# A change to a kernel

A Trainium2 kernel in raw Bass. Each change is traced through the code before it is run; then its result is given, and at the end why.

## The inputs

The reference program's inputs, by name, type and shape:

~~~text
L0_attn_x: float32 [4, 1024, 128]
L0_attn_wq: float32 [128, 128]
L0_attn_wk: float32 [128, 128]
L0_attn_wv: float32 [128, 128]
L0_attn_wo: float32 [128, 128]
L0_attn_bo: float32 [128]
L0_attn_cw1: float32 [16, 32, 1]
L0_attn_cb1: float32 [16, 32]
L0_attn_cw2: float32 [16, 32, 32]
L0_attn_cb2: float32 [16, 32]
L0_attn_cw3: float32 [16, 1, 32]
L0_attn_cb3: float32 [16, 1]
L0_ffn_router_w: float32 [8, 128]
L0_ffn_w1: float32 [8, 128, 512]
L0_ffn_b1: float32 [8, 512]
L0_ffn_w2: float32 [8, 512, 128]
L0_ffn_b2: float32 [8, 128]
L1_attn_Wqkv: float32 [384, 128]
L1_attn_Wout: float32 [128, 128]
L1_attn_alpha: float32 [16, 4]
L1_attn_beta: float32 [16, 4]
L1_ffn_Wqkv: float32 [6, 128, 3072]
L1_ffn_q_scale: float32 [6, 64]
L1_ffn_k_scale: float32 [6, 64]
L1_ffn_Wo: float32 [6, 1024, 128]
L1_ffn_ln_g: float32 [6, 128]
L1_ffn_ln_b: float32 [6, 128]
L1_ffn_W1: float32 [6, 128, 682]
L1_ffn_b1: float32 [6, 682]
L1_ffn_W2: float32 [6, 341, 128]
L1_ffn_b2: float32 [6, 128]
~~~

## The kernel

This version passes the check below. Parts that the changes do not touch are left out, as marked.

~~~python
from contextlib import ExitStack, contextmanager
import numpy as np
import concourse.bass as bass
from concourse import mybir
F32 = mybir.dt.float32
BF16 = mybir.dt.bfloat16
I32 = mybir.dt.int32
ALU = mybir.AluOpType
ACT = mybir.ActivationFunctionType
AX = mybir.AxisListType
P = 128
D = 128
BATCH = 4
SEQ = 1024
NT = BATCH * SEQ // P
# ... lines 16 to 81 left out
def local_attention_stage(nc, y_all, const, dram):
    H, DH, WIN = 16, 8, 7
    PAD = WIN // 2
    WH = WIN * H
    with ExitStack() as ctx:
        def sb(name, shape, dt=F32):
            return ctx.enter_context(nc.sbuf_tensor("a_" + name, shape, dt))
# ... lines 89 to 96 left out
        xin = sb("xin", [P, TB, D])
        xt = sb("xt", [P, SEQ])
        qt = sb("qt", [P, SEQ])
        kt = sb("kt", [P, SEQ + 2 * PAD])
# ... lines 101 to 103 left out
        smax = sb("smax", [P, TB, H])
# ... lines 105 to 128 left out
        xin_ready, xt_turned, xt_ready, q_done, qkv_ready, prod_ready, prod_used, sc_done = (
            sem(s) for s in ("xin_ready", "xt_turned", "xt_ready", "q_done", "qkv_ready", "prod_ready", "prod_used", "sc_done"))
        sc_ready, sub_ready, exp_ready, fw_ready, fw_turned, fwt_ready, spread_done, out_done, stored = (
            sem(s) for s in ("sc_ready", "sub_ready", "exp_ready", "fw_ready", "fw_turned", "fwt_ready", "spread_done", "out_done", "stored"))
        conn_dram = nc.dram_tensor("a_conn_scratch", (WIN, H), F32, kind="Internal").ap()
        with nc.Block() as block:
# ... lines 135 to 194 left out
            def _(eng):
# ... lines 196 to 201 left out
                with eng.Fori(0, BATCH) as b:
                    eng.wait_ge(xt_turned, b + 1)
                    eng.activation(xt[:, :], pa[:].rearrange("p a b -> p (a b)"), ACT.Copy).then_inc(xt_ready, 1)
                    for k, (dst, ps) in enumerate(((qt[:, :], pb), (kt[:, PAD:PAD + SEQ], pc), (vt[:, PAD:PAD + SEQ], pd))):
                        eng.wait_ge(q_done, 3 * b + k + 1)
                        eng.activation(dst, ps[:].rearrange("p a b -> p (a b)"), ACT.Copy,
                                       scale=(float(1.0 / np.float32(np.sqrt(DH))) if k == 0 else 1.0)).then_inc(qkv_ready, 1)
# ... lines 209 to 290 left out
def experts_stage(nc, y_all, const, dram):
    E, HID = 8, 512
    CAP = max(1, int(SEQ * 2.0 / E) + 1)
    HC = HID // P
    with ExitStack() as ctx:
        def sb(name, shape, dt=F32):
            return ctx.enter_context(nc.sbuf_tensor("b_" + name, shape, dt))
# ... lines 298 to 300 left out
        ones = sb("ones", [P, P])
        before = sb("before", [P, P])
        xin = [sb(f"xin{k}", [P, D]) for k in range(2)]
        xt = sb("xt", [P, NT * P])
        score = sb("score", [P, BATCH, E, TB])
        smax = sb("smax", [P, NT])
# ... lines 307 to 317 left out
        total = sb("total", [P, BATCH * E, TB])
        room = sb("room", [P, BATCH * E])
        carry = sb("carry", [P, BATCH * E, TB])
        gates = sb("gates", [P, BATCH * E, TB])
        w1 = [sb(f"w1_{k}", [P, HID]) for k in range(2)]
        w2 = [sb(f"w2_{k}", [P, HC, D]) for k in range(2)]
        b1 = [sb(f"b1_{k}", [P, HC]) for k in range(2)]
# ... lines 325 to 328 left out
        py = [ctx.enter_context(nc.psum_tensor(f"b_py{k}", [P, 4, D], F32)) for k in range(2)]
        pm = [ctx.enter_context(nc.psum_tensor(f"b_pm{k}", [P, 512], F32)) for k in range(2)]
        c_in, ones_ready, xin_ready, turned, xt_ready, routed, logit_ready = (
            sem(s) for s in ("c_in", "ones_ready", "xin_ready", "turned", "xt_ready", "routed", "logit_ready"))
        sub_ready, exp_ready, count_ready, total_ready, eq_ready, rank_ready, ranks_read = (
# ... lines 334 to 342 left out
        with nc.Block() as block:
# ... lines 344 to 425 left out
            def _(eng):
# ... lines 427 to 487 left out
                def step(b, e, m, u, n):
                    eng.wait_ge(w_in[u], (n + 1) * (16 * W_DMAS))
                    for half in range(2):
# ... lines 491 to 494 left out
                        gate = gates[:, bass.ds(m, 1), tiles].rearrange("p a t -> p (a t)").unsqueeze(2).broadcast_to((P, 4, D))
# ... lines 496 to 502 left out
def fourier_attention_stage(nc, y_all, const, dram):
    H, DH = 16, 8
# ... lines 505 to 509 left out
    with ExitStack() as ctx:
        def sb(name, shape, dt=F32):
            return ctx.enter_context(nc.sbuf_tensor("c_" + name, shape, dt))
# ... lines 513 to 521 left out
        xin = sb("xin", [P, TB, D])
# ... lines 523 to 558 left out
        xin_ready, turned, xt_ready, qkv_done, qkv_ready, hi_ready = (
            sem(s) for s in ("xin_ready", "turned", "xt_ready", "qkv_done", "qkv_ready", "hi_ready"))
# ... lines 561 to 573 left out
        with nc.Block() as block:
            @block.sync
            def _(eng):
# ... lines 577 to 590 left out
                with eng.Fori(0, BATCH) as b:
# ... lines 592 to 596 left out
                    for r in range(PARTS):
                        eng.dma_start(qp[8 * r:8 * r + 8, :, :], q_dram[Q_PART[r]].rearrange("(h d) t -> d h t", d=DH)).then_inc(placed, 16)
                        eng.dma_start(kp[8 * r:8 * r + 8, :, :], k_dram[K_PART[r]].rearrange("(h d) t -> d h t", d=DH)).then_inc(placed, 16)
# ... lines 600 to 613 left out
            def _(eng):
# ... lines 615 to 619 left out
                with eng.Fori(0, BATCH) as b:
                    eng.wait_ge(xin_ready, b + 1)
# ... lines 622 to 635 left out
                    def body(g, G, maxima):
                        live = g is not None
# ... lines 638 to 703 left out
            def _(eng):
                eng.wait_ge(f_done, 1)
                eng.activation(kf[:, :], flat(ps[:, 0:2, :]), ACT.Copy).then_inc(f_ready, 1)
                eng.drain()
                eng.activation(kparts[:, 0, :], kf[:, :], ACT.Copy).then_inc(hi_ready, 1)
                eng.wait_ge(zeroed, 1)
                with eng.Fori(0, BATCH) as b:
                    eng.wait_ge(turned, b + 1)
                    eng.activation(xt[:, :], flat(ps[:, 0:2, :]), ACT.Copy).then_inc(xt_ready, 1)
                    for k, (dst, parts) in enumerate(((qf, qparts), (kf, kparts))):
# ... lines 714 to 717 left out
                        eng.activation(dst[:, :], flat(ps[:, 2 + 2 * k:4 + 2 * k, :]), ACT.Copy,
                                       scale=(float(DH) ** -0.5 if k == 0 else 1.0)).then_inc(qkv_ready, 1)
                        eng.drain()
                        eng.activation(parts[:, 0, :], dst[:, :], ACT.Copy).then_inc(hi_ready, 1)
# ... lines 722 to 726 left out
                    def body(g, G, maxima):
                        if g is not None:
                            eng.wait_ge(pv_done, G * N2)
                            eng.activation(vg[:, :, :, 0:DH + 1].rearrange("p t h d -> p t h d"),
                                           ve[:, :, bass.ds(g * GROUP, GROUP), :], ACT.Copy).then_inc(vg_ready, 1)
                            for c in range(N2):
# ... lines 733 to 736 left out
                                eng.activation(pt[c % 4][:, 0:width], ps[:, S2B[c % 4], 0:width], ACT.Exp).then_inc(exp_done, 1)
                    groups(eng, b, body)
                    eng.wait_ge(on_turned, b + 1)
                    eng.activation(ont[:, :], flat(ps[:, 0:2, :]), ACT.Copy).then_inc(ont_ready, 1)
            @block.vector
            def _(eng):
# ... lines 743 to 750 left out
                eng.sem_inc(parts_ready, 1)
                with eng.Fori(0, BATCH) as b:
                    rows = y_all[:, bass.ds(b * TB, TB), :]
                    eng.tensor_copy(xin[:], rows).then_inc(xin_ready, 1)
                    split(qparts, qf, 2 * b + 2)
                    split(kparts, kf, 2 * b + 3)
                    eng.sem_inc(parts_ready, 1)
                    def body(g, G, maxima):
                        live = g is not None
                        for c in range(max(N1 if maxima else 0, N2 + LAG if live else 0)):
                            if maxima and c < N1:
                                hh, (qt, k0, nk, diag) = c // len(S1), S1[c % len(S1)]
                                eng.wait_ge(s1_ready, (G + 1) * N1 + c + 1)
                                eng.tensor_reduce(mx[:, hh, qt, k0 // 512:k0 // 512 + 1], ps[:, S1B[c % 2], 0:nk], AX.X, ALU.max).then_inc(mx_done, 1)
# ... lines 765 to 777 left out
                        if maxima:
                            eng.drain()
                            late = mx[:, :, 4:TB, :]
                            eng.tensor_tensor(late[:, :, :, 0], late[:, :, :, 0], late[:, :, :, 1], ALU.max)
                            eng.drain()
                            eng.tensor_scalar(negm[:, :].rearrange("p (h t) -> p h t", t=TB), mx[:, :, :, 0], -1.0, None, ALU.mult).then_inc(negm_ready, 1)
                            eng.wait_ge(m_turned, G + 2)
                            turned_m = ps[0:GROUP * TB, MB, 0:P]
                            if live:
# ... lines 787 to 794 left out
                    eng.tensor_scalar(rows, ps[:, 2:4, :].rearrange("p a (t d) -> p (a t) d", d=D), 1.0, None, ALU.mult)
                    eng.drain().then_inc(batch_done, 1)
def local_transformer_stage(nc, y_store, x_store, const, dram, x_parked):
    LAYERS, HEADS, DH, WIN = 6, 16, 64, 32
    INNER = HEADS * DH
    FF = int(D * 4 * 2 / 3)
# ... lines 801 to 806 stand in the diff
            return ctx.enter_context(nc.sbuf_tensor("d_" + name, shape, dt))
        sem = ctx.enter_context(stage_semaphores(nc, "d"))
        ident, neg_half = const["ident"], const["neg_half"]
        y_all = token_rows(y_store)
        xs, x1s = x_store, y_store
        wqkv = sb("wqkv", [P, 2, 3 * INNER])
        wo = sb("wo", [P, INNER // P, D])
        w1 = sb("w1", [P, 2 * FF])
        w2 = sb("w2", [P, 3, D])
        xin = [sb(f"xin{p}", [P, P]) for p in range(2)]
        b1 = sb("b1", [P, 2, 6])
        b2 = sb("b2", [P, 2, 1])
        ln_gb = sb("ln_gb", [P, 2, 2])
        qk_scale_rows = sb("qk_scale_rows", [P, 2, 2, DH])
        rot = sb("rot", [P, 2, 2, 2, TB, DH])
        mask = sb("mask", [P, TB, 2 * WIN], BF16)
        ident_b = sb("ident_b", [P, P], BF16)
        keep = sb("keep", [P, TB])
        center = sb("center", [P, P])
        ones = sb("ones", [P, P])
        mean_col = sb("mean_col", [P, 1])
        table_probe = sb("table_probe", [P, 1])
        qk_raw = sb("qk_raw", [P, 2, HEADS, DH])
        qk_sq = sb("qk_sq", [P, 2, HEADS, DH])
        qk_part = [sb(f"qk_part{p}", [P, 2, HEADS, DH]) for p in range(2)]
        qk_swap = sb("qk_swap", [P, 2, HEADS, DH])
        sq_sum = sb("sq_sum", [P, 2 * HEADS])
# ... lines 834 to 849 stand in the diff
        cx = sb("cx", [P, FB])
        cx_sq = sb("cx_sq", [P, FB])
        var_eps = sb("var_eps", [P, 2])
        rstd = sb("rstd", [P, 2])
        rstd_diag = sb("rstd_diag", [P, 2, P])
        xn = sb("xn", [P, FB])
        gate = sb("gate", [P, 3, FB])
        hid = sb("hid", [P, 3, FB])
        ring = [ctx.enter_context(nc.psum_tensor(f"d_ring{k}", [P, 512], F32)) for k in range(3)]
        sp = ctx.enter_context(nc.psum_tensor("d_sp", [P, 2, 8, 2 * WIN], F32))
        op = ctx.enter_context(nc.psum_tensor("d_op", [P, 8, P], F32))
        ff = ctx.enter_context(nc.psum_tensor("d_ff", [P, 2, FB], F32))
        def ff_bank(c):
            return (op[:, 0:4, :].rearrange("p c t -> p (c t)"), op[:, 4:8, :].rearrange("p c t -> p (c t)"), ff[:].rearrange("p a t -> p (a t)"))[c]
# ... lines 864 to 866 left out
        passed, kcarry = sem("passed"), sem("kcarry")
        wo_in, w1_in, w2_in, xin_ready = sem("wo_in"), sem("w1_in"), sem("w2_in"), sem("xin_ready")
        qk_ready, v_ready, t_ready, sq_ready = sem("qk_ready"), sem("v_ready"), sem("t_ready"), sem("sq_ready")
        qk_evac, v_evac, t_evac, cos_done = sem("qk_evac"), sem("v_evac"), sem("t_evac"), sem("cos_done")
        ss_ready, rn_ready, swap_ready, rope_ready = sem("ss_ready"), sem("rn_ready"), sem("swap_ready"), sem("rope_ready")
        s_ready, sub_ready, exp_ready, blocks_ready = sem("s_ready"), sem("sub_ready"), sem("exp_ready"), sem("blocks_ready")
        v_carried, pv_ready, ot_ready, added = sem("v_carried"), sem("pv_ready"), sem("ot_ready"), sem("added")
        rec_ready, pn_ready, band_ready = sem("rec_ready"), sem("pn_ready"), sem("band_ready")
        wo_ready, x1_ready, c_ready, csq_ready, cx_ready, var_done = (
            sem(s) for s in ("wo_ready", "x1_ready", "c_ready", "csq_ready", "cx_ready", "var_done"))
        ve_ready, diag_ready, bc_ready, xn_ready, w1_ready = (
            sem(s) for s in ("ve_ready", "diag_ready", "bc_ready", "xn_ready", "w1_ready"))
        gelu_ready, hid_ready, w2_ready, x2_ready = sem("gelu_ready"), sem("hid_ready"), sem("w2_ready"), sem("x2_ready")
        def layer(n):
            return n // NT
        def parity(n):
            return (n // NT) % 2
        def column(n):
            i = n % NT
            return i * P + i // TB
        def run(eng, slot, layer_start=None, half_way=None):
# ... lines 888 to 911 left out
        with nc.Block() as block:
            @block.sync
            def _(eng):
                for dst, src in ((mask, "d_mask"), (ident_b, "ident_b"), (center, "d_center"), (keep, "d_keep"), (mean_col, "d_mean_col")):
                    eng.dma_start(dst[:], dram[src]).then_inc(tab_in, 16)
                def load(layer, par):
                    one, to = bass.ds(layer, 1), bass.ds(par, 1)
                    eng.dma_start(qk_scale_rows[:].rearrange("p a b d -> p (a b d)"),
                                  dram["d_qk_scale"][one].broadcast_to((P, 4 * DH))).then_inc(rot_in, 16)
                    eng.dma_start(rot[:, to].rearrange("p l a c t d -> p (l a c t d)"), dram["rot_base"].rearrange("p a c t d -> p (a c t d)")).then_inc(rot_in, 16)
                    eng.dma_start(wqkv[:, to, :].rearrange("p l n -> p (l n)"), dram["L1_ffn_Wqkv"][one].rearrange("l d n -> (l d) n")).then_inc(weights_in, 16)
                    eng.dma_start(b1[:, to, :].rearrange("p l c -> p (l c)"), dram["d_b1"][one].rearrange("l p c -> (l p) c")).then_inc(weights_in, 16)
                    eng.dma_start(b2[:, to, :].rearrange("p l c -> p (l c)"), dram["d_b2"][one].rearrange("l p c -> (l p) c")).then_inc(weights_in, 16)
                    eng.dma_start(ln_gb[:, to, :].rearrange("p l c -> p (l c)"), dram["d_ln_gb"][one].rearrange("l p c -> (l p) c")).then_inc(weights_in, 16)
                def load_wo(l):
                    eng.dma_start(wo[:, :, :], dram["L1_ffn_Wo"][bass.ds(l, 1)].rearrange("l (c p) n -> p (l c) n", p=P)).then_inc(wo_in, 16)
                def load_w1(l):
                    eng.dma_start(w1[:, :], dram["L1_ffn_W1"][bass.ds(l, 1)].rearrange("l d n -> (l d) n")).then_inc(w1_in, 16)
                def load_w2(l):
                    one = bass.ds(l, 1)
                    eng.dma_start(w2[:, 0:2, :], dram["L1_ffn_W2"][one, 0:256].rearrange("l (c p) n -> p (l c) n", p=P)).then_inc(w2_in, 16)
                    eng.dma_start(w2[0:FF - 256, 2, :], dram["L1_ffn_W2"][one, 256:FF].rearrange("l p n -> (l p) n")).then_inc(w2_in, 16)
                load(0, 0)
                load_wo(0)
                load_w1(0)
# ... lines 937 to 961 stand in the diff
                    pairs(0, 2, l)
                    eng.wait_ge(wo_ready, (NT // 2) * l)
                    load_wo(l)
                    pairs(2, 3, l)
                    eng.wait_ge(w1_ready, 3 * (NT // 2) * l)
                    load_w1(l)
                    eng.wait_ge(w2_ready, (NT // 2) * l)
                    load_w2(l)
                    if more:
                        eng.wait_ge(x2_ready, (NT // 2) * l)
                        load(l + 1, (l + 1) % 2)
                    pairs(3, 16, l)
# ... lines 974 to 981 stand in the diff
                    eng.wait_ge(tmp_dve, 2 * (b + 1))
                    eng.dma_start(x_store[:, b * SEQ:(b + 1) * SEQ], x_parked[:, b * SEQ:(b + 1) * SEQ]).then_inc(tab_in, 16)
                eng.wait_ge(tab_in, 16 * 9)
                eng.wait_ge(weights_in, 16 * 4 * LAYERS)
            @block.tensor
            def _(eng):
                eng.wait_ge(tab_in, 80)
                for g in range(8):
# ... lines 990 to 992 left out
                    bank = (ring[0][:, :], ring[1][:, :], ff_bank(0), ff_bank(1))[g % 4]
# ... lines 994 to 998 left out
                def layer_start(l):
                    eng.wait_ge(weights_in, (l + 1) * (16 * 4))
                    eng.sem_inc(passed, 1)
                def slot(n, u, k, live):
                    p = u
                    a, s, f, g = live(0), live(1), live(2), live(3)
                    odd, even, late = u == 1 and live(5), u == 0 and live(6), u == 1 and live(7)
                    def qk(c):
                        if c == 1 and f:
                            eng.wait_ge(v_evac, 2 * (n - 1))
# ... lines 1009 to 1012 left out
                    def turn(c):
# ... lines 1014 to 1017 left out
                        elif c == 0 and f:
                            eng.wait_ge(v_evac, 2 * (n - 1))
# ... lines 1020 to 1027 left out
                    def values(c):
                        eng.wait_ge(t_evac, 4 * (n - 1) + 2 * (c + 1))
                        eng.matmul(ring[2 - c][:, :], xin[1 - p][:, :], wqkv[:, bass.ds(par_v, 1), (4 + c) * 512:(5 + c) * 512].rearrange("p l n -> p (l n)"),
                                   start=True, stop=True).then_inc(v_ready, 1)
                    def scores():
# ... lines 1033 to 1040 left out
                        for j in range(8):
                            for o in range(2):
                                r = slice(64 * o, 64 * o + 64)
                                for w in range(4):
                                    mm = eng.matmul(sp[32 * w:32 * w + 32, o, j, :], qt[r, j, 32 * w:32 * w + 32],
                                                    kt[r, j, 32 * w:32 * w + 2 * WIN],
                                                    start=False, stop=True, skip_group_check=True, tile_position=(64 * o, 32 * w))
                        mm.then_inc(s_ready, 1)
                    def attended():
                        eng.wait_ge(band_ready, 128 * (n - 2))
                        eng.wait_ge(ot_ready, n - 3)
                        eng.wait_ge(v_carried, 16 * (n - 3))
                        def place(h):
                            return 64 * (h % 2), 8 * (h % 2) + h // 2
                        for h in range(HEADS):
                            r, at = place(h)
                            eng.matmul(op[r:r + 64, h // 2, :].rearrange("p (w t) -> p w t", t=WIN), v_sb[1 - p][:, h * DH:(h + 1) * DH], band[1 - p][:, :, at, :],
# ... lines 1058 to 1064 stand in the diff
                    if a:
                        par = eng.snap(parity(n))
                        eng.wait_ge(xin_ready, n + 1)
                        qk(0)
                        qk(1)
# ... lines 1070 to 1086 stand in the diff
                        if live(7):
                            eng.wait_ge(x2_ready, k - 2)
                        for c in range(8):
# ... lines 1090 to 1111 stand in the diff
                        for t in range(2):
                            mm = eng.matmul(ff[:, 0, t:t + 1], cx_sq[:, t * P:(t + 1) * P], mean_col[:, :], start=True, stop=True, skip_group_check=True)
                        mm.then_inc(var_done, 1)
                    if even:
                        eng.wait_ge(w1_in, (layer(n - 6) + 1) * 16)
# ... lines 1117 to 1123 stand in the diff
                                                start=True, stop=True, skip_group_check=True)
                            mm.then_inc(w1_ready, 1)
                run(eng, slot, layer_start)
                for g in range(8):
# ... lines 1128 to 1136 left out
            def _(eng):
                for g in range(8):
                    eng.wait_ge(begun, g + 1)
                    bank = (ring[0][:, :], ring[1][:, :], ff_bank(0), ff_bank(1))[g % 4]
                    at = (g // 2) * (SEQ + 1) + (g % 2) * 512
                    eng.activation(xs[0:64, at:at + 512], bank[0:64, :], ACT.Copy).then_inc(begun_act, 1)
                eng.wait_ge(begun_act, 8)
                eng.wait_ge(begun_dve, 8)
                eng.activation(xin[0][:, :], xs[:, 0:P], ACT.Copy).then_inc(xin_ready, 1)
                def layer_start(l):
                    eng.wait_ge(weights_in, (l + 1) * (16 * 4))
                    eng.sem_inc(passed, 1)
# ... lines 1149 to 1155 stand in the diff
                            eng.wait_ge(cos_done, n)
                        eng.wait_ge(qk_ready, 4 * n + c + 1)
                        eng.activation(qk_raw[:, c // 2, 8 * (c % 2):8 * (c % 2) + 8, :].rearrange("p h d -> p (h d)"),
                                       ring[c % 3][:, :], ACT.Copy).then_inc(qk_evac, 1)
                    def square(which):
                        eng.wait_ge(qk_evac, 4 * n + 2 * which + 2)
                        if s:
                            eng.wait_ge(ss_ready, n)
                        eng.activation(qk_sq[:, which].rearrange("p h d -> p (h d)"), qk_raw[:, which].rearrange("p h d -> p (h d)"),
                                       ACT.Square).then_inc(sq_ready, 1)
                    def turned(c):
# ... lines 1167 to 1172 left out
                        eng.activation((qt[:, :, :], kt[:, :, WIN:])[c % 2][:, 4 * half:4 * half + 4, :], src, ACT.Copy).then_inc(t_evac, 1)
                    def attended():
                        eng.wait_ge(pv_ready, n - 2)
                        if live(4) and u == 1:
                            eng.wait_ge(wo_ready, k - 1)
# ... lines 1178 to 1188 stand in the diff
                            if c == 0 and g:
# ... lines 1190 to 1213 stand in the diff
                    if odd:
# ... lines 1215 to 1235 stand in the diff
                        eng.wait_ge(ended, g - 1)
                    at = (g // 2) * (SEQ + 1) + (g % 2) * 512
                    if g == 0:
                        eng.wait_ge(x2_ready, TILES // 2)
                    eng.activation(qk_part[g % 2][0:64].rearrange("p a h d -> p (a h d)")[:, 0:512], xs[0:64, at:at + 512], ACT.Copy).then_inc(tmp_act, 1)
                    if g % 2 == 0:
                        eng.wait_ge(ended, g + 1)
                        eng.activation(y_all[:, 4 * g:4 * g + 4, :], ring[0][:, :].rearrange("p (t d) -> p t d", d=D), ACT.Copy).then_inc(ended_act, 1)
                eng.wait_ge(ended_act, 4)
            @block.vector
            def _(eng):
                eng.memset(ones[:, :], 1.0)
                eng.memset(xs[64:128, 0:4 * (SEQ + 1)].rearrange("p (b c) -> p b c", b=4)[:, :, 0:1], 0.0)
                for g in range(8):
                    eng.wait_ge(begun, g + 1)
                    bank = (ring[0][:, :], ring[1][:, :], ff_bank(0), ff_bank(1))[g % 4]
                    at = (g // 2) * (SEQ + 1) + (g % 2) * 512
                    eng.tensor_copy(xs[64:128, at + 1:at + 513], bank[64:128, :]).then_inc(begun_dve, 1)
                eng.memset(x1s[64:128, 0:4 * (SEQ + 1)].rearrange("p (b c) -> p b c", b=4)[:, :, 0:1], 0.0)
                def tables(l):
                    par = (l + 1) % 2
                    eng.wait_ge(rot_in, (l + 2) * 32)
                    for which in range(2):
                        for cs in range(2):
                            table = rot[:, bass.ds(par, 1), which, cs, :, :].rearrange("p l t d -> p (l t) d")
                            eng.tensor_tensor(table, table, qk_scale_rows[:, which, cs:cs + 1, :].broadcast_to((P, TB, DH)), ALU.mult)
                    eng.drain().then_inc(rot_ready, 1)
                tables(-1)
                def layer_start(l):
                    eng.wait_ge(weights_in, (l + 1) * (16 * 4))
                    eng.sem_inc(passed, 1)
                def slot(n, u, k, live):
                    p = u
                    a, s, f, g = live(0), live(1), live(2), live(3)
                    odd, even, late = u == 1 and live(5), u == 0 and live(6), u == 1 and live(7)
                    halves = ((slice(0, 64), 0), (slice(64, 128), 1))
                    def cosine(which):
                        eng.wait_ge(qk_evac, 4 * n + 2 * which + 2)
                        if which == 0 and f:
                            eng.wait_ge(t_ready, 4 * (n - 1))
# ... lines 1276 to 1286 stand in the diff
                        eng.tensor_reduce(sq_sum[:], qk_sq[:].rearrange("p a h d -> p (a h) d"), AX.X, ALU.add)
                        eng.drain()
                        if s:
                            eng.wait_ge(rn_ready, n)
                        eng.tensor_scalar(sq_clip[:, :], sq_sum[:, :], 1e-24, None, ALU.max).then_inc(ss_ready, 1)
                    def rotated():
                        eng.wait_ge(swap_ready, n + 1)
                        flat = qk_part[p][:].rearrange("p a h d -> p (a h d)")
                        eng.tensor_tensor(flat, flat, qk_swap[:].rearrange("p a h d -> p (a h d)"), ALU.add)
# ... lines 1296 to 1336 stand in the diff
                        for r, up in halves:
                            mm = eng.scalar_tensor_tensor(out=xs[r, bass.ds(at + up, FB)], in0=ff[r, 1, :],
# ... lines 1339 to 1348 stand in the diff
                        par_f = eng.snap(parity(n - 6))
                        eng.wait_ge(bc_ready, k - 2)
                        eng.wait_ge(cx_ready, k - 2)
                        eng.tensor_tensor(xn[:, :], cx[:, :], ff[:, 0, :], ALU.mult)
# ... lines 1353 to 1370 stand in the diff
                run(eng, slot, layer_start, tables)
                for g in range(8):
                    if g >= 2:
                        eng.wait_ge(ended, g - 1)
                    at = (g // 2) * (SEQ + 1) + (g % 2) * 512 + 1
                    eng.tensor_copy(qk_part[g % 2][64:128].rearrange("p a h d -> p (a h d)")[:, 0:512], xs[64:128, at:at + 512]).then_inc(tmp_dve, 1)
                    if g % 2 == 1:
                        eng.wait_ge(ended, g + 1)
                        eng.tensor_copy(y_all[:, 4 * g:4 * g + 4, :], ring[1][:, :].rearrange("p (t d) -> p t d", d=D)).then_inc(ended_dve, 1)
# ... lines 1380 to 1386 stand in the diff
                    eng.wait_ge(rot_ready, l + 1)
                    eng.sem_inc(passed, 1)
                def slot(n, u, k, live):
                    a, s, f = live(0), live(1), live(2)
                    even = u == 0 and live(6)
                    if even:
                        eng.wait_ge(ve_ready, k - 2)
                        eng.tensor_tensor(rstd[:, :], var_eps[:, :], neg_half[:, 0:2], ALU.pow)
# ... lines 1395 to 1406 stand in the diff
                            eng.wait_ge(added, n)
                        hd = DH // 2
                        for which in range(2):
                            eng.wait_ge(qk_evac, 4 * n + 2 * which + 2)
                            for out, src in ((0, hd), (hd, 0)):
                                mm = eng.tensor_tensor(qk_swap[:, which, :, out:out + hd], qk_raw[:, which, :, src:src + hd],
                                                       rot[:, bass.ds(par, 1), which, 1, bass.ds(i, 1), out:out + hd].rearrange("p l t d -> p (l t) d").broadcast_to((P, HEADS, hd)),
                                                       ALU.mult)
                        mm.then_inc(swap_ready, 1)
                        eng.wait_ge(ss_ready, n + 1)
# ... lines 1417 to 1422 stand in the diff
    with ExitStack() as ctx:
        def sb(name, shape, dt=F32):
            return ctx.enter_context(nc.sbuf_tensor(name, shape, dt))
        x_store = sb("x_all", [P, NT * D + BATCH])
        y_store = sb("y_all", [P, NT * D + BATCH])
        x_all, y_all = token_rows(x_store), token_rows(y_store)
        x_parked = nc.dram_tensor("x_parked", (P, NT * D), F32, kind="Internal").ap()
# ... lines 1430 to 1451 left out
def tables():
# ... lines 1453 to 1461 left out
    scale = (base[None, :] ** power[:, None]).astype(np.float32)
    cos, sin = np.cos(freqs), np.sin(freqs)
    rb = np.zeros((P, 2, 2, TB, dh), np.float32)
    for which, s in enumerate((scale, np.float32(1.0) / scale)):
# ... lines 1466 to 1478 left out
    keep = np.ones((P, TB), np.float32)
# ... lines 1480 to 1497 left out
def kernel(**inputs):
# ... lines 1499 to 1504 left out
    b1 = np.zeros((6, 2, 3 * P), np.float32)
# ... lines 1506 to 1539 left out
~~~

## The check

Each version is built for the chip and then run in the instruction-level simulator with its race detector on. The run must end, and the outputs must be finite and agree with the reference within bounds. A version can fail by a data race, a semaphore race, a deadlock, NaN or inf, wrong values, a read of memory that it has not written, or a refusal by the build. The simulator fills memory that was never written with NaN and refuses most reads of bytes that still belong to an earlier tile.

## Change 1, to the kernel above

~~~diff
--- before.py
+++ after.py
@@ -801,6 +801,7 @@
     FFC = [(0, 128), (128, 128), (256, FF - 256)]
     TB = SEQ // P
     TILES = LAYERS * NT
+    FFO = [(2,) + FFC[2], (0,) + FFC[0], (1,) + FFC[1]]
     FB = 2 * P
     with ExitStack() as ctx:
         def sb(name, shape, dt=F32):
@@ -834,16 +835,15 @@
         sq_clip = sb("sq_clip", [P, 2 * HEADS])
         rnorm = sb("rnorm", [P, 2 * HEADS])
         v_sb = [sb(f"v{p}", [P, INNER]) for p in range(2)]
-        v_prev = sb("v_prev", [P, INNER])
+        v_prev = [sb(f"v_prev{p}", [P, INNER]) for p in range(2)]
         qt = sb("qt", [P, 8, P])
         kt = sb("kt", [P, 8, WIN + P])
         smax = sb("smax", [P, HEADS])
-        probs = sb("probs", [P, HEADS, 2 * WIN])
+        probs = [sb(f"probs{p}", [P, HEADS, 2 * WIN]) for p in range(2)]
         psum_row = sb("psum_row", [P, HEADS])
         prec = sb("prec", [P, HEADS])
         own_t = sb("own_t", [P, HEADS, WIN])
         prev_t = sb("prev_t", [P, HEADS, WIN])
-        probs_n = sb("probs_n", [P, HEADS, 2 * WIN])
         band = [sb(f"band{p}", [P, 4, HEADS, WIN]) for p in range(2)]
         band_prev = [sb(f"band_prev{p}", [P, HEADS, WIN]) for p in range(2)]
         ot = sb("ot", [P, 8, 2, P])
@@ -937,25 +937,28 @@
                 load_w2(0)
                 eng.wait_ge(zeroed, 1)
                 def slot(n, u, f, g):
-                    if f:
-                        eng.wait_ge(blocks_ready, n - 1)
+                    if g:
+                        eng.wait_ge(blocks_ready, n - 2)
                         eng.sem_inc(passed, 1)
-                        if f == 2:
-                            eng.wait_ge(pv_ready, n - 3)
+                        if g == 2:
+                            eng.wait_ge(pv_ready, n - 4)
                         for w in range(4):
                             r = slice(32 * w, 32 * w + 32)
-                            eng.dma_start(band[u][r, w, :, :], own_t[r, :, :]).then_inc(band_ready, 16)
-                            to = band[u][32 * w - 32:32 * w, w, :, :] if w else band_prev[u][96:128, :, :]
+                            eng.dma_start(band[1 - u][r, w, :, :], own_t[r, :, :]).then_inc(band_ready, 16)
+                            to = band[1 - u][32 * w - 32:32 * w, w, :, :] if w else band_prev[1 - u][96:128, :, :]
                             eng.dma_start(to, prev_t[r, :, :]).then_inc(band_ready, 16)
-                    if g:
-                        eng.wait_ge(pv_ready, n - 2)
-                        eng.dma_start(v_prev[P - WIN:P, :], v_sb[1 - u][P - WIN:P, :]).then_inc(v_carried, 16)
+                    if f:
+                        eng.wait_ge(v_evac, 2 * (n - 1))
+                        if g:
+                            eng.sem_inc(passed, 1)
+                            eng.wait_ge(pv_ready, n - 2)
+                        eng.dma_start(v_prev[u][P - WIN:P, :], v_sb[u][P - WIN:P, :]).then_inc(v_carried, 16)
                 def pairs(lo, hi, l):
                     with eng.Fori(lo, hi) as k:
                         for u in range(2):
-                            slot(l * NT + k * 2 + u, u, 2, True)
+                            slot(l * NT + k * 2 + u, u, True, 2)
                 for n in range(4):
-                    slot(n, n % 2, int(n >= 2), n >= 3)
+                    slot(n, n % 2, n >= 2, int(n >= 3))
                 load(1, 1)
                 pairs(2, 16, 0)
                 def through(l, more):
@@ -974,8 +977,8 @@
                 with eng.Fori(1, LAYERS - 1) as l:
                     through(l, True)
                 through(LAYERS - 1, False)
-                slot(TILES, 0, 2, True)
-                slot(TILES + 1, 1, 2, True)
+                for n in range(TILES, TILES + 3):
+                    slot(n, n % 2, n < TILES + 1, 2)
                 eng.wait_ge(v_carried, 16 * (TILES - 1))
                 for b in range(BATCH):
                     eng.wait_ge(tmp_act, 2 * (b + 1))
@@ -1058,7 +1061,7 @@
                                        start=(h % 8 < 2), stop=False, skip_group_check=True, tile_position=(0, r))
                         for h in range(HEADS):
                             r, at = place(h)
-                            mm = eng.matmul(op[r:r + 64, h // 2, 0:WIN], v_prev[96:128, h * DH:(h + 1) * DH],
+                            mm = eng.matmul(op[r:r + 64, h // 2, 0:WIN], v_prev[p][96:128, h * DH:(h + 1) * DH],
                                             band_prev[1 - p][96:128, at, :],
                                             start=False, stop=True, skip_group_check=True, tile_position=(96, r))
                         mm.then_inc(pv_ready, 1)
@@ -1070,17 +1073,21 @@
                     if a:
                         qk(2)
                         qk(3)
-                    if late:
-                        eng.wait_ge(w2_in, (layer(n - 7) + 1) * 32)
-                        eng.wait_ge(hid_ready, 3 * (k - 2))
-                        for c, (lo, w) in enumerate(FFC):
-                            mm = eng.matmul(ff[:, 1, :], w2[0:w, c, :], hid[0:w, c, :], start=(c == 0), stop=(c == 2))
-                        mm.then_inc(w2_ready, 1)
                     if s:
                         turn(0)
                         turn(1)
                         turn(2)
                         turn(3)
+                        par_v = eng.snap(parity(n - 1))
+                    if even:
+                        eng.wait_ge(diag_ready, k - 2)
+                        eng.matmul(ff[:, 0, :], ones[:, :], rstd_diag[:].rearrange("p u t -> p (u t)"), start=True, stop=True).then_inc(bc_ready, 1)
+                    if late:
+                        eng.wait_ge(w2_in, (layer(n - 7) + 1) * 32)
+                        eng.wait_ge(hid_ready, 3 * (k - 2))
+                        for at, (c, lo, w) in enumerate(FFO):
+                            mm = eng.matmul(ff[:, 1, :], w2[0:w, c, :], hid[0:w, c, :], start=(at == 0), stop=(at == 2))
+                        mm.then_inc(w2_ready, 1)
                     if odd:
                         eng.wait_ge(wo_in, (layer(n - 5) + 1) * 16)
                         eng.wait_ge(ot_ready, n - 3)
@@ -1090,22 +1097,19 @@
                             mm = eng.matmul(ff[:, 0, :], wo[:, c, :], ot[:, c, :, :].rearrange("p u t -> p (u t)"),
                                             start=(c == 0), stop=(c == 7))
                         mm.then_inc(wo_ready, 1)
-                    if u == 0 and g:
-                        attended()
-                    if even:
-                        eng.wait_ge(diag_ready, k - 2)
-                        eng.matmul(ff[:, 0, :], ones[:, :], rstd_diag[:].rearrange("p u t -> p (u t)"), start=True, stop=True).then_inc(bc_ready, 1)
+                    if s and u == 0:
+                        values(0)
+                        values(1)
                     if s:
                         scores()
                     if odd:
                         eng.wait_ge(x1_ready, k - 1)
                         eng.matmul(ff[:, 1, :], center[:, :], x1s[:, bass.ds(eng.snap(column(n - 5)), FB)], start=True, stop=True).then_inc(c_ready, 1)
-                    if u == 1 and g:
-                        attended()
-                    if s:
-                        par_v = eng.snap(parity(n - 1))
+                    if s and u == 1:
                         values(0)
                         values(1)
+                    if g:
+                        attended()
                     if odd:
                         eng.wait_ge(csq_ready, k - 1)
                         eng.wait_ge(cx_ready, k - 1)
@@ -1117,7 +1121,7 @@
                         eng.wait_ge(xn_ready, k - 2)
                         if g:
                             eng.wait_ge(ot_ready, n - 2)
-                        for c, (lo, w) in enumerate(FFC):
+                        for c, lo, w in FFO:
                             bank = ff_bank(c)
                             for part, at in ((1, 0), (0, FB)):
                                 mm = eng.matmul(bank[0:w, at:at + FB], w1[:, part * FF + lo:part * FF + lo + w], xn[:, :],
@@ -1149,7 +1153,7 @@
                 def slot(n, u, k, live):
                     p = u
                     a, s, f, g = live(0), live(1), live(2), live(3)
-                    odd, even = u == 1 and live(5), u == 0 and live(6)
+                    odd, late = u == 1 and live(5), u == 1 and live(7)
                     def raw(c):
                         if c == 0 and s:
                             eng.wait_ge(swap_ready, n)
@@ -1178,11 +1182,12 @@
                         eng.activation(ot[:, :, 1 - p, :], op[:], ACT.Copy).then_inc(ot_ready, 1)
                     def exponent(m):
                         eng.wait_ge(sub_ready, m + 1)
-                        eng.activation(probs[:], probs[:], ACT.Exp, scale=8.0).then_inc(exp_ready, 1)
+                        eng.activation(probs[1 - p][:], probs[1 - p][:], ACT.Exp, scale=8.0).then_inc(exp_ready, 1)
+                    def next_input():
+                        if s:
+                            eng.wait_ge(v_ready, 2 * n)
+                        eng.activation(xin[1 - p][:, :], xs[:, bass.ds(eng.snap(column(n + 1)), P)], ACT.Copy).then_inc(xin_ready, 1)
                     def values():
-                        eng.wait_ge(v_ready, 2 * n)
-                        if live(-1):
-                            eng.activation(xin[1 - p][:, :], xs[:, bass.ds(eng.snap(column(n + 1)), P)], ACT.Copy).then_inc(xin_ready, 1)
                         for c in range(2):
                             if c == 0 and g:
                                 eng.wait_ge(pv_ready, n - 2)
@@ -1190,24 +1195,35 @@
                                 eng.wait_ge(v_carried, 16 * (n - 2))
                             eng.wait_ge(v_ready, 2 * (n - 1) + c + 1)
                             eng.activation(v_sb[1 - p][:, c * 512:(c + 1) * 512], ring[2 - c][:, :], ACT.Copy).then_inc(v_evac, 1)
+                    def gates():
+                        par_f = eng.snap(parity(n - 7))
+                        for at, (c, lo, w) in enumerate(FFO):
+                            eng.wait_ge(w1_ready, 3 * (k - 3) + at + 1)
+                            eng.activation(gate[0:w, c, :], ff_bank(c)[0:w, 0:FB], ACT.Gelu,
+                                           bias=b1[0:w, bass.ds(par_f, 1), 3 + c:4 + c].rearrange("p l c -> p (l c)")).then_inc(gelu_ready, 1)
                     if a:
                         raw(0)
                         raw(1)
-                    if f and u == 1:
-                        exponent(n - 2)
+                        if u == 0:
+                            square(0)
+                    if late:
+                        gates()
                     if a:
-                        square(0)
                         raw(2)
                         raw(3)
+                        if u == 0:
+                            square(1)
                     if s:
                         turned(0)
                         turned(1)
+                    if a and u == 1:
+                        square(0)
+                        square(1)
+                    if s:
                         turned(2)
                         turned(3)
-                    if a:
-                        square(1)
-                    if g and u == 0:
-                        attended()
+                    if live(-1) and u == 0:
+                        next_input()
                     if s:
                         eng.wait_ge(s_ready, n)
                         eng.activation(kt[:, :, 0:WIN], kt[:, :, P:P + WIN], ACT.Copy, scale=keep[:, bass.ds(eng.snap((n - 1) % TB), 1)]).then_inc(kcarry, 1)
@@ -1215,21 +1231,13 @@
                         eng.wait_ge(c_ready, k - 1)
                         eng.activation(cx_sq[:, :], ff[:, 1, :], ACT.Square).then_inc(csq_ready, 1)
                         eng.activation(cx[:, :], ff[:, 1, :], ACT.Copy).then_inc(cx_ready, 1)
-                    if s and u == 1:
-                        exponent(n - 1)
-                    if g and u == 1:
+                    if live(-1) and u == 1:
+                        next_input()
+                    if g:
                         attended()
                     if s:
                         values()
-                    elif live(-1):
-                        eng.activation(xin[1 - p][:, :], xs[:, bass.ds(eng.snap(column(n + 1)), P)], ACT.Copy).then_inc(xin_ready, 1)
-                    if even:
-                        eng.activation(table_probe[:, :], keep[:, 0:1], ACT.Gelu)
-                        par_f = eng.snap(parity(n - 6))
-                        for c, (lo, w) in enumerate(FFC):
-                            eng.wait_ge(w1_ready, 3 * (k - 3) + c + 1)
-                            eng.activation(gate[0:w, c, :], ff_bank(c)[0:w, 0:FB], ACT.Gelu,
-                                           bias=b1[0:w, bass.ds(par_f, 1), 3 + c:4 + c].rearrange("p l c -> p (l c)")).then_inc(gelu_ready, 1)
+                        exponent(n - 1)
                 run(eng, slot, layer_start)
                 for g in range(8):
                     if g >= 2:
@@ -1276,11 +1284,11 @@
                         return eng.tensor_tensor(qk_part[p][:, which], qk_raw[:, which],
                                                  rot[:, bass.ds(par, 1), which, 0, bass.ds(i, 1), :].rearrange("p l t d -> p (l t) d").broadcast_to((P, HEADS, DH)), ALU.mult)
                     def blocks():
-                        eng.wait_ge(pn_ready, n - 1)
-                        if g:
-                            eng.wait_ge(band_ready, 128 * (n - 2))
-                        eng.transpose(own_t[:], probs_n[:, :, WIN:2 * WIN])
-                        eng.transpose(prev_t[:], probs_n[:, :, 0:WIN])
+                        eng.wait_ge(pn_ready, n - 2)
+                        if live(4):
+                            eng.wait_ge(band_ready, 128 * (n - 3))
+                        eng.transpose(own_t[:], probs[1 - p][:, :, WIN:2 * WIN])
+                        eng.transpose(prev_t[:], probs[1 - p][:, :, 0:WIN])
                         eng.drain().then_inc(blocks_ready, 1)
                     def squares():
                         eng.wait_ge(sq_ready, 2 * n + 2)
@@ -1296,41 +1304,39 @@
                         eng.drain().then_inc(added, 1)
                     def centred():
                         eng.wait_ge(s_ready, n)
-                        if f:
-                            eng.wait_ge(pn_ready, n - 1)
+                        if g:
+                            eng.wait_ge(blocks_ready, n - 2)
                         eng.tensor_reduce(smax[:], sp[:].rearrange("p o j k -> p (o j) k"), AX.X, ALU.max)
                         eng.drain()
-                        eng.tensor_tensor(probs[:], sp[:].rearrange("p o j k -> p (o j) k"), smax[:, :].unsqueeze(2).broadcast_to((P, HEADS, 2 * WIN)),
+                        eng.tensor_tensor(probs[1 - p][:], sp[:].rearrange("p o j k -> p (o j) k"), smax[:, :].unsqueeze(2).broadcast_to((P, HEADS, 2 * WIN)),
                                           ALU.subtract).then_inc(sub_ready, 1)
                     if a:
                         par, i = eng.snap(parity(n)), eng.snap(n % TB)
                     def total():
                         eng.wait_ge(exp_ready, n - 1)
-                        eng.tensor_reduce(psum_row[:], probs[:], AX.X, ALU.add)
+                        eng.tensor_reduce(psum_row[:], probs[p][:], AX.X, ALU.add)
                         eng.drain()
                         if g:
                             eng.wait_ge(pn_ready, n - 2)
                         eng.reciprocal(prec[:], psum_row[:]).then_inc(rec_ready, 1)
-                    if f and u == 0:
-                        total()
+                    if g:
+                        blocks()
                     if s:
                         eng.wait_ge(rn_ready, n)
                         heads = qk_part[1 - p][:].rearrange("p a h d -> p (a h) d")
                         eng.tensor_tensor(heads, heads, rnorm[:, :].unsqueeze(2).broadcast_to((P, 2 * HEADS, DH)),
                                           ALU.mult).then_inc(rope_ready, 1)
+                    if f:
+                        total()
                     if late:
                         par_f = eng.snap(parity(n - 7))
-                        for c, (lo, w) in enumerate(FFC):
-                            eng.wait_ge(gelu_ready, 3 * (k - 3) + c + 1)
-                            if c == 0 and live(9):
+                        for at, (c, lo, w) in enumerate(FFO):
+                            eng.wait_ge(gelu_ready, 3 * (k - 3) + at + 1)
+                            if at == 0 and live(9):
                                 eng.wait_ge(w2_ready, k - 3)
                             eng.scalar_tensor_tensor(out=hid[0:w, c, :], in0=ff_bank(c)[0:w, FB:2 * FB],
                                                      scalar=b1[0:w, bass.ds(par_f, 1), c:c + 1].rearrange("p l c -> p (l c)"), in1=gate[0:w, c, :],
                                                      op0=ALU.add, op1=ALU.mult).then_inc(hid_ready, 1)
-                    if f and u == 1:
-                        total()
-                    if a:
-                        cosine(0)
                     if late:
                         at = eng.snap(column(n - 7))
                         eng.wait_ge(w2_ready, k - 2)
@@ -1339,10 +1345,6 @@
                                                           scalar=b2[r, bass.ds(par_f, 1), :].rearrange("p l c -> p (l c)"),
                                                           in1=x1s[r, bass.ds(at + up, FB)], op0=ALU.add, op1=ALU.add)
                         mm.then_inc(x2_ready, 1)
-                    if a:
-                        cosine(1).then_inc(cos_done, 1)
-                    if f:
-                        blocks()
                     if a:
                         squares()
                     if even:
@@ -1353,18 +1355,19 @@
                         eng.drain()
                         gb = ln_gb[:, bass.ds(par_f, 1), :].rearrange("p l c -> p (l c)")
                         eng.tensor_scalar(xn[:, :], xn[:, :], gb[:, 0:1], gb[:, 1:2], ALU.mult, ALU.add).then_inc(xn_ready, 1)
+                    if a:
+                        cosine(0)
+                        cosine(1).then_inc(cos_done, 1)
                     if odd:
                         at = eng.snap(column(n - 5))
                         eng.wait_ge(wo_ready, k - 1)
                         for r, up in halves:
                             mm = eng.tensor_tensor(x1s[r, bass.ds(at + up, FB)], xs[r, bass.ds(at + up, FB)], ff[r, 0, :], ALU.add)
                         mm.then_inc(x1_ready, 1)
-                    if u == 0 and a:
+                    if a:
                         rotated()
                     if s:
                         centred()
-                    if u == 1 and a:
-                        rotated()
                     if odd:
                         eng.wait_ge(var_done, k - 1)
                         eng.tensor_scalar(var_eps[:, :], ff[:, 0, 0:2], 1e-5, None, ALU.add).then_inc(ve_ready, 1)
@@ -1380,7 +1383,7 @@
                 eng.wait_ge(ended_dve, 4)
             @block.gpsimd
             def _(eng):
-                for z in (v_prev[:, :], kt[:, :, 0:WIN], band[0][:], band[1][:]):
+                for z in (v_prev[0][:, :], v_prev[1][:, :], kt[:, :, 0:WIN], band[0][:], band[1][:]):
                     eng.memset(z, 0.0)
                 eng.drain().then_inc(zeroed, 1)
                 def layer_start(l):
@@ -1395,12 +1398,6 @@
                         eng.drain()
                         eng.tensor_tensor(rstd_diag[:], ident[:, :].unsqueeze(1).broadcast_to((P, 2, P)), rstd[:, :].unsqueeze(2).broadcast_to((P, 2, P)),
                                           ALU.mult).then_inc(diag_ready, 1)
-                    if f:
-                        eng.wait_ge(rec_ready, n - 1)
-                        if live(3):
-                            eng.wait_ge(blocks_ready, n - 2)
-                        eng.tensor_tensor(probs_n[:], probs[:], prec[:, :].unsqueeze(2).broadcast_to((P, HEADS, 2 * WIN)),
-                                          ALU.mult).then_inc(pn_ready, 1)
                     if a:
                         par, i = eng.snap(parity(n)), eng.snap(n % TB)
                         if s:
@@ -1417,6 +1414,10 @@
                         if s:
                             eng.wait_ge(rope_ready, n)
                         eng.tensor_tensor(rnorm[:, :], sq_clip[:, :], neg_half[:, 0:2 * HEADS], ALU.pow).then_inc(rn_ready, 1)
+                    if f:
+                        eng.wait_ge(rec_ready, n - 1)
+                        eng.tensor_tensor(probs[u][:], probs[u][:], prec[:, :].unsqueeze(2).broadcast_to((P, HEADS, 2 * WIN)),
+                                          ALU.mult).then_inc(pn_ready, 1)
                 run(eng, slot, layer_start)
 STAGES = (local_attention_stage, experts_stage, fourier_attention_stage, local_transformer_stage,)
 def build(nc, dram, out):
~~~

### Trace

1. The hunks, in diff order:
- `FFO` is a new chunk order 2, 0, 1.
- `v_prev` and `probs` become pairs, and `probs_n` goes.
- SP `slot`: the band DMAs move to tile n-3 under `g`. The `v_prev[u]` copy moves to tile n-2 under `f`, on `v_carried`. The warm-up and tail calls follow.
- PE: `v_prev[p]` is read; `bc`, w2, `values` and `attended` are reordered; w1/w2 loops use `FFO`.
- ACT: `probs[1 - p]`, `next_input`, `gates` in the odd slot, and reordered squares, `attended` and `exponent`.
- DVE: `blocks` at tile n-3, `probs` by parity, and moved `total`, cosines and `rotated`.
- Pool: zeroes both `v_prev` and normalizes `probs[u]` in place at the end of the slot.

2. Space. `v_prev` adds 1024*4 = 4096 bytes, the second `probs` adds 4096, and `probs_n` returns 4096, so growth is 4096 bytes per partition. The printed stage-d tensors come to about 172,100 bytes, and the two stores add 32,800. That is about 204,900 against about 212,800 usable, before constants, of which only ident and neg_half are visible here. Nothing printed shows an overflow.

3. Probs parity. `centred` at slot n writes tile n-1 into `probs[1 - p]`. Its last reader is `blocks` for tile n-3, covered by `eng.wait_ge(blocks_ready, n - 2)`. At slot 3 tile 2 goes to probs[0], after tile 0 was transposed. `total` waits `exp_ready >= n - 1` and reads tile n-2 in `probs[p]`. Pool waits `rec_ready >= n - 1`, and `blocks` waits `pn_ready >= n - 2`. Every transfer of the buffer has a wait.

4. Bands. SP at slot n places tile n-3 into `band[1 - u]`, and the last reader there is tile n-5. `pv_ready >= n - 4` counts tiles 0..n-5. At n=5 that is 1, for tile 0. `own_t` and `prev_t` are rewritten only after `band_ready >= 128 * (n - 3)`. That wait also means one band batch is complete before `blocks_ready` lets the next be issued, so `band_ready` never mixes two batches.

5. Could the moved FFN chunks deadlock or collide in `op`/`ff`? In an even slot PE writes w1 after `attended`, with `ot_ready >= n - 2` and `xn_ready`. In the next odd slot ACT `gates` reads with `3 * (k - 3) + at + 1`, the pair of n-7. DVE then makes `hid`, and PE's w2 waits `hid_ready >= 3 * (k - 2)` before it overwrites ff[:,1]. PE's wo waits `x2_ready >= k - 2` before touching the same bank, and `attended` follows on PE. All orders use 2, 0, 1, so counter and chunk agree. The start flag is on `at == 0`.

6. Could the reordered engines cycle? In odd slots DVE reaches `w2_ready` before `squares`. PE's w2 follows the turns, and ACT does `turned(0)`, `turned(1)` before `square`. In even slots PE runs `values` before `scores`, matching ACT's `next_input` on `v_ready >= 2 * n` ahead of `s_ready`. In odd slots both sides place `c_ready` before values. The turn/ring internals are partly left out; no printed cycle appears.

7. `v_prev` data. SP at slot n copies tile n-2 into `v_prev[u]`. PE `attended` at slot n (tile n-3) reads `v_prev[p]`, holding tile n-4, copied in SP slot n-2 as copy number n-3. The wait `v_carried >= 16 * (n - 3)` names exactly that copy. Overwriting waits `pv_ready >= n - 2`. Tile 0 at n=3 reads zeroed `v_prev[1]`. By data alone the counts are right; the final total is TILES-1 copies.

8. Can two copies be in flight on `v_carried` when one of those waits is tested? Take copy 3 (tile 2, issued at SP slot 4) and copy 4 (tile 3, SP slot 5). Copy 4 waits `v_evac >= 8` and `pv_ready >= 3`.
- `v_evac` 8 is ACT `values` at slot 4, which waited `v_carried >= 32`: copies 1 and 2 only.
- `pv_ready` 3 is PE `attended` at slot 5, which waited `v_carried >= 32`, again copies 1 and 2, plus `band_ready >= 384`.
- SP's own `blocks_ready >= 3` leads to `pn_ready` and `band_ready >= 256`, neither depending on copy 3.

Nothing requires copy 3 to have landed before copy 4 is issued.

9. The consumers of copy 3 are ACT `values` at slot 5, `eng.wait_ge(v_carried, 16 * (n - 2))` = 48, and PE `attended` at slot 6, 16*3 = 48. ACT tests 48 after `pv_ready >= 3`, the same event that releases copy 4 on SP. With 32 posted, 48 can be met by part of copy 3 and part of copy 4. The Trainium skill's DMA page states this: two in-flight DMAs sharing one semaphore let the later one's early engine completions fill the count, and the same queue does not order completions. A middle slot n=50 repeats it with copies 48 and 49 and the threshold 768.

10. Did the earlier version have this hole? There the copy of tile n-3 waited `pv_ready >= n - 2`, and that `attended` itself had waited `v_carried >= 16 * (n - 3)`, every earlier copy. So each copy was issued after all previous ones had landed. The second `v_prev` removes that chain: `attended` now waits for a copy one older than the last issued. The `passed` increment adds no wait on `v_carried`.

11. Weighing. Parity, band, FFN and ordering checks close on printed waits. The remaining fault is the shared `v_carried` count with two copies outstanding. In likely timing copy 3 lands long before copy 4, so values would come out right and no hang follows; an ordering check on the semaphore should object first. The doubt is whether the detector takes transfers on one SP queue as ordered. The forecast is a semaphore race on `v_carried`.

Verdict before the run: it fails with a semaphore race (chance of passing: 32 in 100).

### Result

The version failed with a data race.

~~~text
RaceCondition: Single-core race (core 0)
READ(d_qk_part0) without proper synchronization with prior op WRITE(d_qk_part0) which is DVE instruction #2301, but this READ is only synchronized with DVE instructions through #2299.
Prior Instruction I-10875 : DVE TensorTensor wait:S[d_qk_evac]>=2 out=[dt.float32@d_qk_part0_set:[[2048, 128], [1, 1024]]] in=[dt.float32@d_qk_raw_set:[[2048, 128], [1, 1024]], dt.float32@d_rot_set:[[4096, 128], [0, 16], [1, 64]]] op=AluOpType.mult 
Current Instruction I-10879 : DVE TensorTensor wait:S[d_swap_ready]>=1 out=[dt.float32@d_qk_part0_set:[[2048, 128], [1, 2048]]] in=[dt.float32@d_qk_part0_set:[[2048, 128], [1, 2048]], dt.float32@d_qk_swap_set:[[2048, 128], [1, 2048]]] op=AluOpType.add 
~~~

## Trying a fix

The message sets `cosine(0)` (I-10875, DVE #2301, first 1024 elements of `d_qk_part0`) against the add in `rotated` (I-10879), which reads all 2048; that read is synchronized only through #2299. Before the change `squares`, with its `eng.drain()`, stood between them. The moved `cosine(0)` and `cosine(1)` now follow `squares`, and `odd` is false in slot 0, so `rotated` comes next. `swap_ready` belongs to Pool and orders no DVE write. A drain at the head of `rotated` covers both cosines in every slot and keeps the new order. Separately, steps 8 to 10 hold: `v_prev[u]` copies can overlap on `v_carried`. Copy n-1 must wait for `16 * (n - 2)`; one SP wait serves both the ACT and the PE reader.

~~~diff
--- before.py
+++ after.py
@@ -953,4 +953,6 @@
                             eng.sem_inc(passed, 1)
                             eng.wait_ge(pv_ready, n - 2)
+                            eng.sem_inc(passed, 1)
+                            eng.wait_ge(v_carried, 16 * (n - 2))
                         eng.dma_start(v_prev[u][P - WIN:P, :], v_sb[u][P - WIN:P, :]).then_inc(v_carried, 16)
                 def pairs(lo, hi, l):
@@ -1299,4 +1301,5 @@
                         eng.tensor_scalar(sq_clip[:, :], sq_sum[:, :], 1e-24, None, ALU.max).then_inc(ss_ready, 1)
                     def rotated():
+                        eng.drain()
                         eng.wait_ge(swap_ready, n + 1)
                         flat = qk_part[p][:].rearrange("p a h d -> p (a h d)")
~~~

The drain completes both cosine writes before the add. The added wait counts copies 1 to n-2, all issued earlier on SP, so it cannot deadlock by itself; at n=3 it asks for 16, from the copy issued in slot 2. No space is added. `passed` rises more often. Another fault from the broad reordering may still be hidden behind this early one, so the forecast is a pass with moderate confidence. Chance of passing: 70 in 100.

The patched version passed the check.

The run confirms that the drain closes the pair in the message; the patched version was not run on a chip. The drain also holds `rotated()` behind the `x1s` add in odd slots. No run tested the `v_carried` hunk alone. "steps 8 to 10 hold" and "can overlap on `v_carried`" are false: `pv_ready` already implies that the previous copy has landed, so that wait is redundant. "orders no DVE write" is too wide: Pool waits for `added`, so `swap_ready` orders earlier ones, but neither cosine.

## Why change 1 failed

A DVE read needs its earlier DVE write synchronized even on the same engine; the message shows this. The drain inside `squares()` gave that order before the change.

Harm on a chip is unclear (not run). The Trainium skill's VectorE page measures stale same-engine reads without a semaphore and says one intervening op removes them. `cosine(1)` stands between the named pair, but directly before `rotated()` in even slots.

The trace in hindsight. No step visited the pair. Step 1 lists "moved `total`, cosines and `rotated`", yet no later step sets down their new neighbours; step 6 follows `squares` only for deadlock.

Step 8's "Nothing requires copy 3 to have landed" is also wrong. `pv_ready` >= 3 needs `band_ready` >= 384, whose last batch SP issues in slot 5, after copy 3. The Trainium skill's DMA page makes each increment a strongly ordered write behind every earlier write of that SDMA engine; both transfers span 32 partitions, so by its rule both use 16 engines. Copy 3 has therefore landed, its increments included, before copy 4 is issued. Step 9's mixed count, step 10's hole and step 11's forecast fall with it; step 10's account of the earlier version stands. Step 11's claim that the ordering checks close on printed waits is false as well, since no wait or drain covers `rotated()` after the cosines. The patched version adds a wait on `v_carried`, so its pass does not test the copies without that wait; the argument above rests on the code and the page.

To carry over. When a reorder makes a DVE reader follow its DVE writer, find the drain or completion wait that now lies between them; a wait on another engine's product counts only if that product depended on the write.
